# A change to a kernel

A Trainium2 kernel in raw Bass. Each change is traced through the code before it is run; then its result is given, and at the end why.

## The inputs

The reference program's inputs, by name, type and shape:

~~~text
L0_attn_a_x: float32 [2, 2048, 256]
L0_attn_a_gamma: float32 [256]
L0_attn_a_w_qkva: float32 [768, 256]
L0_attn_b_W_q: float32 [256, 1024]
L0_attn_b_W_k: float32 [256, 1024]
L0_attn_b_W_v: float32 [256, 1024]
L0_attn_b_W_o: float32 [1024, 256]
L0_ffn_W1: float32 [1024, 256]
L0_ffn_b1: float32 [1024]
L0_ffn_W2: float32 [256, 1024]
L0_ffn_b2: float32 [256]
~~~

## The kernel

This version passes the check below. Parts that the changes do not touch are left out, as marked.

~~~python
import concourse.bass as bass
from concourse import mybir
from contextlib import ExitStack
FP32 = mybir.dt.float32
FP32R = mybir.dt.float32r
ALU = mybir.AluOpType
ACT = mybir.ActivationFunctionType
START = 1
P = 128
B, T, D = 2, 2048, 256
DC = D // P
BLK = 512
CH = BLK // P
NBLK = T // BLK
TILES = T // P
FF = 1024
FC = FF // P
H, DK = 16, 64
PAIRS = H // 2
CHUNK = P // 2
CHUNKS = T // CHUNK
# ... lines 22 to 25 left out
def hybrid_kernel(nc, x_d, gamma_d, wqkva_d, wq_d, wk_d, wv_d, wo_d, w1_d, b1_d, w2_d, b2_d, out_d):
# ... lines 27 to 30 left out
    with outer:
        def sbuf(stack, name, shape, dtype=FP32):
            return stack.enter_context(nc.sbuf_tensor(name, shape, dtype))
        def semaphores(stack):
# ... lines 35 to 47 left out
            def sem(name):
                used.append(nc.alloc_semaphore(name))
                return used[-1]
# ... lines 51 to 72 left out
        bank = [outer.enter_context(nc.psum_tensor(f"bank{i}", [P, BLK], FP32)) for i in range(8)]
# ... lines 74 to 84 left out
        class LayerNorm:
# ... lines 86 to 117 left out
            def pe_transpose(self, pe, b, n, banks):
                pe.wait_ge(self.normalised[b], START + (n + 1) * CH)
                for k in range(DC):
                    for c in range(CH):
                        last = nc.tensor.transpose(bank[banks[k]][:, c * P:(c + 1) * P],
                                                   self.xn[:, b, c, k * P:(k + 1) * P], ident[:, :])
                    last.then_inc(self.transposed[b], 1)
            def act_high(self, act, b, n, banks, scale=None):
                for k in range(DC):
                    act.wait_ge(self.transposed[b], START + n * DC + k + 1)
                    nc.scalar.activation(self.xhi[:, b, k, :], bank[banks[k]][:, :], ACT.Identity,
                                         scale=1.0 if scale is None else scale[:, k:k + 1])\
                        .then_inc(self.high_done[b], 1)
            def dve_low(self, dve, b, n, banks, scale=None):
                for k in range(DC):
                    dve.wait_ge(self.high_done[b], START + n * DC + k + 1)
                    if scale is None:
                        nc.vector.tensor_tensor(self.xlo[:, b, k, :], bank[banks[k]][:, :],
                                                self.xhi[:, b, k, :].bitcast(FP32), ALU.subtract)\
                            .then_inc(self.low_done[b], 1)
                    else:
                        nc.vector.scalar_tensor_tensor(self.xlo[:, b, k, :], bank[banks[k]][:, :],
                                                       scale[:, k:k + 1], self.xhi[:, b, k, :].bitcast(FP32),
                                                       ALU.mult, ALU.subtract).then_inc(self.low_done[b], 1)
        w2t_again = wv_hi[:, :, :].rearrange("p a b -> p (a b)").rearrange("p (f d) -> p f d", d=D)
        ln = LayerNorm(outer, semaphores(outer)[1])
        wq_loaded = semaphores(outer)[0]("wq_loaded")
        work = -(-nc.sbuf_base // 32) * 32
        def place(name, kb, shape, dtype=FP32):
            return nc.alloc_sbuf_tensor_at(name, shape, dtype, offset=work + kb * 1024)
        wq_hi = place("wq_hi", 24, [P, PAIRS * DC * P], FP32R)
        wq_lo = place("wq_lo", 32, [P, PAIRS * DC * P], FP32R)
        def chunked(x):
            return x[:, :, :, :].rearrange("p s k (q b t) -> p s k q b t", q=4, b=B)
# ... lines 152 to 161 left out
        with ExitStack() as st:
            sem, sems = semaphores(st)
# ... lines 164 to 192 left out
            kv_ready, a_ready, q_ready = sems("A_kv"), sems("A_a"), sems("A_q")
            gate_done, scan_done, carry_done, y_done = sems("A_gate"), sems("A_scan"), sems("A_carry"), sems("A_y")
            y_transposed, x_added, carry_zero = sems("A_yt"), sems("A_xadd"), sem("A_zero")
            XB, KV, AB, QB, YB = (0, 1), (2, 3), 4, 5, (6, 7)
            WAB, SUMB = (2, 3, 4), 6
            WT = 2 * DC * FF // BLK
# ... lines 199 to 276 left out
            def _(pe):
# ... lines 278 to 303 left out
                def project(b, i, h):
# ... lines 305 to 307 left out
                    for what, dst, part, ready in (("kv", KV[h], 1, kv_ready), ("a", AB, 2, a_ready), ("q", QB, 0, q_ready)):
# ... lines 309 to 314 left out
                        for k in range(DC):
                            cols = slice(part * D + h * P, part * D + (h + 1) * P)
# ... lines 317 to 359 left out
            def _(act):
                start_counts(act, ln.high_done, gate_done)
                def step(b, i, first, last):
# ... lines 363 to 368 left out
                    if last:
                        for g in range(b * WT // B, (b + 1) * WT // B):
                            act.wait_ge(wt_ready, g + 1)
                            dst = (w1t if g < WT // 2 else w2t)[:, :, :].rearrange(flat)
                            cols = slice(g % (WT // 2) * BLK, (g % (WT // 2) + 1) * BLK)
# ... lines 374 to 395 left out
            def _(dve):
# ... lines 397 to 476 left out
                for n in range(len(WAB)):
                    dve.wait_ge(wa_high, n + 1)
                    cols = slice(n * D, (n + 1) * D)
# ... lines 480 to 489 left out
        def feed_forward(tag, stage, w1t, w2t):
            with ExitStack() as st:
                sem, sems = semaphores(st)
# ... lines 493 to 495 left out
                h_ready, gelu_done, hhigh_done, hlow_done = sem(f"{tag}_h"), sem(f"{tag}_gelu"), sem(f"{tag}_hhigh"), sem(f"{tag}_hlow")
                out_ready, x_added, b2_added = sems(f"{tag}_out"), sems(f"{tag}_xadd"), sems(f"{tag}_b2")
# ... lines 498 to 502 left out
                XB, HB, OB = (0, 1), (2, 3), ((4, 5), (6, 7))
# ... lines 504 to 558 left out
                def _(pe):
                    start_counts(pe, h_ready, out_ready)
                    def up(b, i, f, first):
                        n = b * FC + f
                        if f == 0:
                            pe.wait_ge(ln.low_done[b], START + (n0 + i + 1) * DC)
                        if not first or n > 1:
                            pe.wait_ge(gelu_done, START + i * (2 * FC) + n - 1)
                        for k in range(DC):
                            w = w1t[:, k, f * P:(f + 1) * P]
                            nc.tensor.matmul(bank[HB[f % 2]][:, :], w, ln.xhi[:, b, k, :], start=(k == 0), stop=False)
                            last = nc.tensor.matmul(bank[HB[f % 2]][:, :], w, ln.xlo[:, b, k, :],
                                                    start=False, stop=(k == DC - 1))
                        last.then_inc(h_ready, 1)
                    def down(b, i, part):
# ... lines 574 to 577 left out
                        dst = bank[OB[b][c // 2]][:, (c % 2) * D:(c % 2 + 1) * D]
# ... lines 579 to 609 left out
                def _(act):
# ... lines 611 to 614 left out
                    def iteration(i, first, last):
                        for b in range(B):
# ... lines 617 to 630 left out
                            if first:
# ... lines 632 to 634 left out
                                for m in range(4):
                                    nc.scalar.copy(split_view(wk_hi, m), raw_view(m)).then_inc(raw_high, 1)
# ... lines 637 to 645 left out
                def _(dve):
                    start_counts(dve, hlow_done, x_added)
                    def add_rows(b, i, j):
# ... lines 649 to 651 left out
                        nc.vector.tensor_tensor(rows(b, i, 2 * j, 2), bank[OB[b][j]][:, :], rows(b, i, 2 * j, 2),
                                                ALU.add).then_inc(x_added[b], 1)
                    def iteration(i, first, last):
                        for b in range(B):
# ... lines 656 to 661 left out
                            for f in range(FC):
# ... lines 663 to 665 left out
                                if f == 1:
                                    if last:
                                        dve.wait_ge(x_added[b], START + 2)
# ... lines 669 to 678 left out
                    def tail():
                        for b in range(B):
                            for k in range(DC):
                                dve.wait_ge(ln.high_done[b], START + (n0 + NBLK) * DC + k + 1)
                                nc.vector.tensor_tensor(chunked(ln.xlo)[:, :, k, :, b, :],
                                                        bank[XB[k]][:, :].rearrange("p (s q t) -> p s q t", s=2, q=4),
                                                        chunked(ln.xhi)[:, :, k, :, b, :].bitcast(FP32), ALU.subtract)\
                                    .then_inc(ln.low_done[b], 1)
                            add_rows(1, NBLK - 1, b)
                    steps(iteration, tail)(dve)
        feed_forward("B", 1, w1t[:, :, :], w2t[:, :, :])
# ... lines 690 to 700 stand in the diff
            state_s = place("state_s", 64, [P, B, PAIRS, DK])
            state_z = place("state_z", 68, [P, B, PAIRS, DK])
            v_all = place("v_all", 72, [P, 2, H * DK])
            ot_hi = place("ot_hi", 80, [P, PAIRS, P], FP32R)
            ot_lo = place("ot_lo", 84, [P, PAIRS, P], FP32R)
            landed = place("landed", 88, [P, 4, PAIRS, 32])
# ... lines 707 to 713 stand in the diff
            lo_s = place("D_lo_s", 64, [P, FC, BLK], FP32R)
            def hidden(n):
                return hidden_all[:, n % 4, :]
# ... lines 717 to 720 left out
            h_ready, gelu_done, hhigh_done, hlow_done = sem("D_h"), sem("D_gelu"), sem("D_hhigh"), sem("D_hlow")
            down_ready, d_xadd, b2_added, stored = sems("D_out"), sems("D_xadd"), sems("D_b2"), sem("D_store")
            mask_zero, mask_full, masks_done, state_zero = sem("C_maskzero"), sem("C_maskfull"), sem("C_masks"), sem("C_zero")
            w1_loaded, w2_loaded = sem("D_w1load"), sem("D_w2load")
            k_ready, k_done, q_ready, q_done = sem("C_k"), sem("C_kd"), sem("C_q"), sem("C_qd")
            v_ready, v_done = sem("C_v"), sem("C_vd")
# ... lines 727 to 752 stand in the diff
                return j // 2 + 1 if j % 2 == 0 and j // 2 + 1 < KQ_BLOCKS else None
# ... lines 754 to 766 stand in the diff
                return 5 if t == 1 else 3
            def to_prepare(i, b):
# ... lines 769 to 772 left out
            def _(sp):
                def save_turned(scratch, tile, ready, saved, count):
                    sp.wait_ge(ready, 2 * (count + 1))
# ... lines 776 to 807 left out
                sp.wait_ge(v_ready, 2 * CHUNKS)
# ... lines 809 to 819 left out
                sp.wait_ge(k_landed, 64 * CHUNKS)
                sp.wait_ge(u_landed, 64 * LAST_STATE)
            @block.gpsimd
            def _(pool):
# ... lines 824 to 841 left out
                for i in range(NBLK):
                    for b in range(B):
                        if i + 1 < NBLK and i + b > 0:
                            ln.pool_rstd(pool, b, nd + i + 1)
                        pool.wait_ge(ln.normalised[b], START + (nd + i + 1) * CH)
                        nc.gpsimd.tensor_tensor(rows(b, i, 0, CH).rearrange("p (n d) -> p n d", d=D),
                                                rows(b, i, 0, CH).rearrange("p (n d) -> p n d", d=D),
                                                b2_sb[:, None, :].to_broadcast([P, CH, D]),
                                                ALU.add).then_inc(b2_added[b], 1)
            @block.tensor
            def _(pe):
                def project(blk, x, w_hi, w_lo, to, ready):
                    if blk >= 4:
                        pe.wait_ge(x_low, 2 * (blk // 2 - 1))
                    slot, cols = blk // 2 % 2, slice(blk % 2 * 2 * P, (blk % 2 + 1) * 2 * P)
                    for e in range(2):
                        dst = bank[to][:, e * 2 * P:(e + 1) * 2 * P]
# ... lines 859 to 862 left out
                    last.then_inc(ready, 1)
                def project_k(blk, x):
                    project(blk, x, wk_hi, wk_lo, k_bank(blk, x), k_ready)
                def project_q(blk, x):
                    project(blk, x, wq_hi, wq_lo, q_bank(blk, x), q_ready)
                def values(j, x):
                    slot, tok, cols = j // 4 % 2, slice(j % 4 * P, (j % 4 + 1) * P), slice(x * BLK, (x + 1) * BLK)
                    dst = bank[v_bank(j, x)][:, :]
                    for k in range(DC):
                        x_hi, x_lo = ln.xhi[:, slot, k, tok], ln.xlo[:, slot, k, tok]
                        nc.tensor.matmul(dst, x_hi, wv_hi[:, k, cols], start=(k == 0), stop=False)
                        nc.tensor.matmul(dst, x_hi, wv_lo[:, k, cols], start=False, stop=False)
                        last = nc.tensor.matmul(dst, x_lo, wv_hi[:, k, cols], start=False, stop=(k == DC - 1))
                    last.then_inc(v_ready, 1)
                def scores_of(j, keys, bank_of, ready):
                    for p in range(PAIRS):
                        for h in range(2):
                            for b in range(B):
                                last = nc.tensor.matmul(bank[bank_of[h]][half(b), p * CHUNK:(p + 1) * CHUNK], keys(p, h, b),
                                                        qt[half(h), j // 2 % 2, p, j % 2, b, :], start=True, stop=True)
                            if p == PAIRS - 1:
                                last.then_inc(ready, 1)
                def by_states(j, b):
                    for p in range(PAIRS):
# ... lines 887 to 908 stand in the diff
                        cols = slice(p * CHUNK, (p + 1) * CHUNK)
                        for b in range(B):
                            for h in range(2):
                                last = nc.tensor.matmul(bank[OB[b]][half(1 - h), cols],
                                                        v_all[half(b), j % 2, p * P + h * DK:p * P + (h + 1) * DK],
# ... lines 914 to 928 stand in the diff
                        for b in range(B):
                            for h in range(2):
                                last = nc.tensor.matmul(bank[ZB[b]][half(h), cols], urow[half(b), p, half(h)],
                                                        v_all[half(b), j % 2, p * P + h * DK:p * P + (h + 1) * DK],
                                                        start=True, stop=True)
                            if p == PAIRS - 1:
                                last.then_inc(z_ready, 1)
                def out_product(i):
                    dst = bank[out_bank(i)][:, 0:D]
# ... lines 938 to 944 left out
                def up(n):
                    b, f = n // FC % 2, n % FC
                    if n == 0:
                        pe.wait_ge(w1_loaded, 16)
                    if f == 0:
                        pe.wait_ge(ln.low_done[b], START + (nd + n // FC // 2 + 1) * DC)
                    if n > 1:
                        pe.wait_ge(gelu_done, n - 1)
                    for k in range(DC):
                        w = w1t_again[:, k, f * P:(f + 1) * P]
                        nc.tensor.matmul(bank[up_bank(n)][:, :], w, ln.xhi[:, b, k, :], start=(k == 0), stop=False)
                        last = nc.tensor.matmul(bank[up_bank(n)][:, :], w, ln.xlo[:, b, k, :], start=False, stop=(k == DC - 1))
                    last.then_inc(h_ready, 1)
                def down(t, part):
                    i, b = t // 2, t % 2
                    if part == 0:
# ... lines 961 to 967 stand in the diff
                            pe.wait_ge(o_low, 2 * CHUNKS)
                    c = part // 2
                    dst = bank[DO[b][c // 2]][:, (c % 2) * D:(c % 2 + 1) * D]
                    for f in range(part % 2 * (FC // 2), (part % 2 + 1) * (FC // 2)):
                        nc.tensor.matmul(dst, hid_hi(b, f)[:, c * P:(c + 1) * P], w2t_again[:, f, :], start=(f == 0), stop=False)
# ... lines 973 to 976 left out
                def prepare(b, n):
                    if b:
                        pe.wait_ge(ln.low_done[0], START + (n + 1) * DC)
                    else:
# ... lines 981 to 1029 stand in the diff
                pe.wait_ge(wq_loaded, 32)
                for x in range(4):
                    project_q(0, x)
                for j in range(CHUNKS):
                    even, blk = j % 2 == 0, q_block(j) or k_block(j)
# ... lines 1035 to 1143 stand in the diff
                pe.wait_ge(v_done, 2 * j)
                pe.wait_ge(b_masked, 2 * j)
                o_by_scores(j - 1)
                up(FC + 2)
# ... lines 1148 to 1150 left out
                for t in range(1, TASKS):
# ... lines 1152 to 1154 left out
                    for f in range(started, FC):
# ... lines 1156 to 1159 left out
                        if target and f == prepare_at(t):
                            if t == 1:
                                pe.wait_ge(x_added, CHUNKS)
# ... lines 1163 to 1168 left out
            def _(act):
                def store_k(blk, x):
# ... lines 1171 to 1173 left out
                    nc.scalar.copy(kt[:, 2 * x:2 * x + 2, :, :, :].rearrange("p n c b t -> p (n c b t)"),
                                   bank[k_bank(blk, x)][:, :]).then_inc(k_done, 1)
                def store_q(blk, x):
                    act.wait_ge(q_ready, 4 * blk + x + 1)
                    nc.scalar.copy(qt[:, blk % 2, 2 * x:2 * x + 2, :, :, :].rearrange("p n c b t -> p (n c b t)"),
                                   bank[q_bank(blk, x)][:, :]).then_inc(q_done, 1)
                def store_v(j, x):
                    act.wait_ge(v_ready, 2 * j + x + 1)
                    nc.scalar.copy(v_all[:, j % 2, x * BLK:(x + 1) * BLK], bank[v_bank(j, x)][:, :]).then_inc(v_done, 1)
# ... lines 1183 to 1191 stand in the diff
                        nc.scalar.copy(ot_hi[:, :, half(b)], bank[OB[b]][:, :].rearrange("p (m t) -> p m t", m=PAIRS))\
                            .then_inc(o_high, 1)
                def store_rows(landed_tile, rows_tile, done):
                    for g in range(2):
                        pairs = slice(g * 4, g * 4 + 4)
                        nc.scalar.copy(rows_tile[:, pairs, :].rearrange("p m (r d) -> p m r d", r=4),
                                       landed_tile[:, :, pairs, :].rearrange("p r m d -> p m r d")).then_inc(done, 1)
# ... lines 1199 to 1205 stand in the diff
                    if j:
                        act.wait_ge(z_ready, 2 * j)
                    store_rows(landed, urow, urow_done)
                def gelu(n):
# ... lines 1210 to 1215 left out
                    nc.scalar.activation(hidden(n), bank[up_bank(n)][:, :], ACT.Gelu, bias=b1_sb[:, f:f + 1]).then_inc(gelu_done, 1)
                def hidden_high(n):
                    act.wait_ge(gelu_done, n + 1)
                    nc.scalar.copy(hid_hi(n // FC % 2, n % FC), hidden(n)).then_inc(hhigh_done, 1)
# ... lines 1220 to 1227 left out
                for j in range(CHUNKS):
                    even, blk = j % 2 == 0, q_block(j) or k_block(j)
# ... lines 1230 to 1245 left out
                        store_u_rows(j - 1)
                    if even:
                        for x in range(2):
# ... lines 1249 to 1254 stand in the diff
                    elif blk:
                        for x in range(2):
# ... lines 1257 to 1272 stand in the diff
                hidden_high(FC + 1)
                hide(FC + 2)
                for t in range(1, TASKS):
                    target = to_prepare(t // 2, t % 2)
                    started = EARLY - FC if t == 1 else 0
                    for f in range(started, FC):
# ... lines 1279 to 1281 left out
                        if target and f == prepare_at(t) + 1:
                            ln.act_high(act, target[0], nd + target[1], DX)
                    hidden_high(t * FC + FC - 1)
            @block.vector
            def _(dve):
# ... lines 1287 to 1293 stand in the diff
                        dve.wait_ge(krow_done, 2 * j)
                    for g in range(2):
                        dve.wait_ge(k_done, 4 * (j // 2) + 2 * g + 2)
                        pairs = slice(g * 4, g * 4 + 4)
                        nc.vector.transpose(k32[:, :, pairs, :],
                                            kt[:, pairs, j % 2, :, :].rearrange("p n b t -> p n (b t)")
# ... lines 1300 to 1313 stand in the diff
                        nc.vector.tensor_tensor(ot_lo[:, :, half(b)], bank[OB[b]][:, :].rearrange("p (m t) -> p m t", m=PAIRS),
                                                ot_hi[:, :, half(b)].bitcast(FP32), ALU.subtract).then_inc(o_low, 1)
                def add_out(i):
# ... lines 1317 to 1321 left out
                    last.then_inc(x_added, 1)
# ... lines 1323 to 1328 left out
                def add_down(t, j):
# ... lines 1330 to 1333 left out
                    nc.vector.tensor_tensor(rows(b, i, 2 * j, 2), bank[DO[b][j]][:, :], rows(b, i, 2 * j, 2),
                                            ALU.add).then_inc(d_xadd[b], 1)
                def normalise_for(b, i):
                    dve.wait_ge(ln.rstd_done[b], START + nd + i + 1)
# ... lines 1338 to 1347 left out
                def chunk_normalise(m):
                    dve.wait_ge(x_rstd, m + 1)
                    if m:
                        dve.wait_ge(x_turned, 2 * m)
# ... lines 1352 to 1354 left out
                                                    ln_rstd[:, b, c:c + 1], ALU.subtract, ALU.mult).then_inc(x_normal, 1)
                def chunk_low(m):
                    slot = m % 2
# ... lines 1358 to 1364 stand in the diff
                for c in range(2):
                    nc.vector.tensor_copy(causal[half(c), :], causal_full[half(c), half(c)]).then_inc(masks_done, 1)
                turn_keys(0)
                dve.wait_ge(masks_done, 2)
# ... lines 1369 to 1380 stand in the diff
                        low(0)
                        low(1)
                    if j == CHUNKS - 1:
                        low(4)
                        low(5)
                        ln.dve_statistics(dve, 0, 1, nd + 1)
# ... lines 1387 to 1393 stand in the diff
                            dve.wait_ge(x_added, 8)
                            ln.dve_statistics(dve, 0, 0, nd)
                        else:
                            chunk_statistics(norm_of(j + 1) - 2)
                    if norm_of(j):
# ... lines 1399 to 1407 left out
                    if not even and j > 1:
                        add_out(j - 2)
                    if j == CHUNKS - 1:
# ... lines 1411 to 1429 stand in the diff
                low(FC + 1)
                low(FC + 2)
                normalise_for(0, 1)
                add_out(CHUNKS - 1)
                ln.dve_statistics(dve, 1, 1, nd + 1)
# ... lines 1435 to 1472 left out
~~~

## The check

Each version is built for the chip and then run in the instruction-level simulator with its race detector on. The run must end, and the outputs must be finite and agree with the reference within bounds. A version can fail by a data race, a semaphore race, a deadlock, NaN or inf, wrong values, a read of memory that it has not written, or a refusal by the build. The simulator fills memory that was never written with NaN and refuses most reads of bytes that still belong to an earlier tile.

## Change 1, to the kernel above

~~~diff
--- before.py
+++ after.py
@@ -690,11 +690,12 @@
         tern.close()
         with ExitStack() as st:
             sem, sems = semaphores(st)
-            sc_a = place("sc_a", 0, [P, 2, PAIRS, CHUNK])
-            sc_b = place("sc_b", 4, [P, 2, PAIRS, CHUNK])
+            sc_and_k = place("sc_and_k", 0, [P, 2, PAIRS, 2, CHUNK])
+            sc_a = sc_and_k[:, 0, :, :, :]
+            krow = sc_and_k[:, 1, :, :, :].rearrange("p m h d -> p m (h d)")
+            sc_b = place("sc_b", 16, [P, 2, PAIRS, CHUNK])
             ut = place("ut", 8, [P, B, PAIRS, CHUNK])
             urow = place("urow", 12, [P, PAIRS, P])
-            krow = place("krow", 16, [P, PAIRS, P])
             k32 = place("k32", 20, [P, 4, PAIRS, 32])
             kt = place("kt", 40, [P, PAIRS, 2, B, CHUNK])
             qt = place("qt", 48, [P, 2, PAIRS, 2, B, CHUNK])
@@ -707,7 +708,7 @@
             hidden_all = place("D_hidden", 92, [P, 4, BLK])
             causal = place("causal", 100, [P, CHUNK])
             causal_full = sc_b[:, 0, 0:2, :].rearrange("p m t -> p (m t)")
-            turned = sc_a[:, :, :, :].rearrange("p h m t -> p (h m t)").rearrange("p (t m d) -> p t m d", t=4, m=PAIRS)
+            turned = sc_a.rearrange("p m h t -> p (m h t)").rearrange("p (t m d) -> p t m d", t=4, m=PAIRS)
             w1t_again = place("D_w1t", 24, [P, DC, FF], FP32R)
             lo_w = place("D_lo_w", 32, [P, FC, BLK], FP32R)
             hi_q = place("D_hi_q", 48, [P, FC, BLK], FP32R)
@@ -727,26 +728,26 @@
             a_ready, a_masked, b_ready, b_masked = sem("C_a"), sem("C_am"), sem("C_b"), sem("C_bm")
             u_ready, ut_done = sem("C_u"), sem("C_ut")
             by_state_done = sem("C_bystate")
-            s_ready, s_added, z_ready, z_added = sem("C_s"), sem("C_sa"), sem("C_z"), sem("C_za")
+            s_added, z_ready, z_added = sem("C_sa"), sem("C_z"), sem("C_za")
             o_ready, o_high, o_low = sem("C_o"), sem("C_oh"), sem("C_ol")
             u_turned, u_saved, u_landed, urow_done = sem("C_uturned"), sem("C_usaved"), sem("C_uland"), sem("C_urow")
             k_turned, k_saved, k_landed, krow_done = sem("C_kturned"), sem("C_ksaved"), sem("C_kland"), sem("C_krow")
             out_ready, x_added = sem("C_out"), sem("C_xadd")
             x_stats, x_moments, x_vare, x_rstd = sem("C_xstats"), sem("C_xmoments"), sem("C_xvare"), sem("C_xrstd")
             x_normal, x_turned, x_high, x_low = sem("C_xnormal"), sem("C_xturned"), sem("C_xhigh"), sem("C_xlow")
-            SB, UB, OB = (0, 1, 2, 3), (4, 5), (6, 7)
-            AB, KB, ZB, BB = (SB[0], SB[1]), (SB[0], SB[1]), (SB[2], SB[3]), (SB[2], SB[3])
+            UB, WB, OB = ((0, 1), (2, 3)), (4, 5), (6, 7)
+            AB, ZB, BB, XB = WB, UB[0], UB[0], (WB[1], WB[0])
             n0 = 2 * NBLK
             nd = n0 + 1
             LAST_STATE = CHUNKS - 1
             LAG = 2
             TASKS = 2 * NBLK
-            DX, DO = UB, ((SB[1], SB[2]), OB)
-            UP_BANK = (SB[0], SB[3], UB[1], UB[0], SB[2], SB[3], SB[0], SB[2])
+            DX, DO = UB[1], (UB[0], OB)
+            UP_BANK = (*WB, *UB[1], *UB[1])
             EARLY, EARLY_PARTS = FC + 3, 2
             block = st.enter_context(nc.Block())
             def up_bank(n):
-                return UP_BANK[n] if n < len(UP_BANK) else (SB[0], SB[3])[n % 2]
+                return UP_BANK[n] if n < len(UP_BANK) else WB[n % 2]
             def half(h):
                 return slice(h * DK, (h + 1) * DK)
             def q_block(j):
@@ -754,13 +755,19 @@
             def k_block(j):
                 return (j + 1) // 2 if j % 2 and (j + 1) // 2 < KQ_BLOCKS else None
             def k_bank(blk, x):
-                return (SB[2], SB[3], SB[0], SB[2])[x] if blk else SB[x]
+                return (*UB[1], *WB)[x] if blk else (*UB[0], *UB[1])[x]
             def q_bank(blk, x):
-                return (SB[0], SB[3], UB[1], UB[0])[x] if blk else (*UB, *OB)[x]
+                return (*WB, *UB[1])[x] if blk else (*WB, *OB)[x]
             def v_bank(j, x):
-                return ((SB[3], UB[0]), (SB[0], UB[1]))[j % 2][x]
+                return (WB, UB[1])[j % 2][x]
             def out_bank(i):
-                return UB[0] if i % 2 else SB[2]
+                if i == CHUNKS - 1:
+                    return UB[1][0]
+                return WB[0] if i % 2 else UB[1][1]
+            def u_cols(p, what, n=1):
+                return slice(p % 4 * P + what * CHUNK, p % 4 * P + (what + n) * CHUNK)
+            def of_bank(b, g, what):
+                return bank[UB[b][g]][:, :].rearrange("p (m w t) -> p m w t", m=4, w=2)[:, :, what, :]
             def norm_of(j):
                 return (j + 3) // 4 if j % 4 == 1 and j > 4 else None
             def prepare_at(t):
@@ -887,22 +894,23 @@
                         cols = slice(p * CHUNK, (p + 1) * CHUNK)
                         for h in range(2):
                             if j < CHUNKS:
-                                last = nc.tensor.matmul(bank[UB[b]][half(h), cols], state_s[half(h), b, p, :],
-                                                 qt[half(h), j // 2 % 2, p, j % 2, b, :],
-                                                 start=(p == 0), stop=False, skip_group_check=True)
+                                last = nc.tensor.matmul(bank[UB[b][p // 4]][half(h), u_cols(p, 0)], state_s[half(h), b, p, :],
+                                                        qt[half(h), j // 2 % 2, p, j % 2, b, :],
+                                                        start=(p % 4 == 0), stop=False, skip_group_check=True)
                             if j:
                                 last = nc.tensor.matmul(bank[OB[b]][half(1 - h), cols], state_z[half(h), b, p, :],
-                                                 qt[half(h), (j - 1) // 2 % 2, p, (j - 1) % 2, b, :],
-                                                 start=(p == 0), stop=False, skip_group_check=True)
+                                                        qt[half(h), (j - 1) // 2 % 2, p, (j - 1) % 2, b, :],
+                                                        start=(p == 0), stop=False, skip_group_check=True)
                     last.then_inc(by_state_done, 1)
-                def u_by_scores(j):
+                def u_and_s(j):
+                    n = 2 if j < LAST_STATE else 1
                     for p in range(PAIRS):
-                        cols = slice(p * CHUNK, (p + 1) * CHUNK)
                         for b in range(B):
                             for h in range(2):
-                                last = nc.tensor.matmul(bank[UB[b]][half(h), cols], krow[half(b), p, half(h)],
-                                                        sc_a[half(b), h, p, :], start=False, stop=True, skip_group_check=True)
-                            if p == PAIRS - 1:
+                                last = nc.tensor.matmul(bank[UB[b][p // 4]][half(h), u_cols(p, 0, n)], krow[half(b), p, half(h)],
+                                                        sc_and_k[half(b), 0:n, p, h, :], start=False, stop=True,
+                                                        skip_group_check=True)
+                            if p % 4 == 3:
                                 last.then_inc(u_ready, 1)
                 def o_by_scores(j):
                     for p in range(PAIRS):
@@ -914,15 +922,6 @@
                                                         sc_b[half(b), h, p, :], start=False, stop=True, skip_group_check=True)
                             if p == PAIRS - 1:
                                 last.then_inc(o_ready, 1)
-                def change_s(j):
-                    for p in range(PAIRS):
-                        cols = slice(p * DK, (p + 1) * DK)
-                        for b in range(B):
-                            for h in range(2):
-                                k = krow[half(b), p, half(h)]
-                                last = nc.tensor.matmul(bank[KB[b]][half(h), cols], k, k, start=True, stop=True)
-                            if p == PAIRS - 1:
-                                last.then_inc(s_ready, 1)
                 def change_z(j):
                     for p in range(PAIRS):
                         cols = slice(p * DK, (p + 1) * DK)
@@ -961,7 +960,6 @@
                         pe.wait_ge(hlow_done, (t + 1) * FC)
                         if t == 0:
                             pe.wait_ge(w2_loaded, 16)
-                            pe.wait_ge(x_added, CHUNKS - 1)
                         if i:
                             pe.wait_ge(d_xadd[b], 2 * i)
                         elif b:
@@ -981,49 +979,38 @@
                         pe.wait_ge(ln.low_done[1], START + n * DC)
                     ln.pe_transpose(pe, b, n, DX)
                 def bs_banks_free(j, b):
-                    if j % 2:
+                    if b == 0:
+                        if j > 1:
+                            pe.wait_ge(z_added, 2 * (j - 1))
+                        elif j:
+                            pe.wait_ge(b_masked, 2 * j)
+                    elif j % 2:
                         if j == CHUNKS - 1:
-                            pe.wait_ge(gelu_done, 4)
+                            pe.wait_ge(gelu_done, 6)
                         else:
-                            pe.wait_ge(q_done, 4 * (q_block(j - 1) + 1))
+                            pe.wait_ge(k_done, 4 * k_block(j) + 2)
                     elif j:
-                        if b == 0 and j > 3:
-                            pe.wait_ge(x_added, j - 2)
-                        if b == 0 and norm_of(j - 1):
-                            if norm_of(j - 1) < 2 * NBLK:
-                                pe.wait_ge(x_low, 2 * (norm_of(j - 1) - 1))
-                            else:
-                                pe.wait_ge(ln.low_done[0], START + (nd + 1) * DC)
-                        if b == 0 and j == CHUNKS:
-                            pe.wait_ge(ln.low_done[1], START + (nd + 1) * DC)
-                        pe.wait_ge(v_done, 2 * j)
-                    else:
-                        pe.wait_ge(q_done, 4)
+                        pe.wait_ge(x_added, j - 1)
                     if j > 1:
                         pe.wait_ge(o_low, 2 * (j - 2) + b + 1)
-                        pe.wait_ge(z_added, 2 * (j - 2) + b + 1)
                 def first_group(j):
                     if 2 <= j <= CHUNKS:
                         pe.wait_ge(urow_done, 2 * (j - 1))
                         pe.wait_ge(b_masked, 2 * j)
                         change_z(j - 2)
                     if j < CHUNKS:
-                        if j:
-                            pe.wait_ge(s_added, 2 * j)
-                            if j % 2 == 0:
-                                pe.wait_ge(v_done, 2 * j)
-                        pe.wait_ge(k_done, 4 * (j // 2 + 1))
-                        pe.wait_ge(q_done, 4 * (j // 2 + 1))
+                        if j % 2:
+                            pe.wait_ge(v_done, 2 * j)
+                        else:
+                            if j > 3:
+                                pe.wait_ge(x_added, j - 2)
+                            if norm_of(j - 1) and norm_of(j - 1) < 2 * NBLK:
+                                pe.wait_ge(x_low, 2 * (norm_of(j - 1) - 1))
+                            elif norm_of(j - 1):
+                                pe.wait_ge(ln.low_done[0], START + (nd + 1) * DC)
+                            pe.wait_ge(k_done, 4 * (j // 2 + 1))
+                            pe.wait_ge(q_done, 4 * (j // 2 + 1))
                         scores_of(j, lambda p, h, b: kt[half(h), p, j % 2, b, :], AB, a_ready)
-                def sb_free(j, x):
-                    if x == 0:
-                        pe.wait_ge(a_masked, 2 * j + 1)
-                    elif j > 1:
-                        pe.wait_ge(z_added, 2 * (j - 2) + x - 1)
-                    elif j == 1:
-                        pe.wait_ge(b_masked, x - 1)
-                    else:
-                        pe.wait_ge(k_done, 4)
                 pe.wait_ge(state_zero, 2)
                 for x in range(4):
                     project_k(0, x)
@@ -1035,109 +1022,85 @@
                     first_group(j)
                     if even:
                         if j > 1:
-                            sb_free(j, 2)
+                            pe.wait_ge(v_done, 2 * j)
                             out_product(j - 2)
                     elif blk:
+                        pe.wait_ge(q_done, 4 * (q_block(j - 1) + 1))
                         for x in range(2):
-                            sb_free(j, 2 + x)
                             project_k(blk, x)
                     else:
-                        for x in range(2):
-                            sb_free(j, 2 + x)
-                            up(4 + x)
+                        pe.wait_ge(gelu_done, 4)
+                        for n in (4, 5):
+                            up(n)
+                    if j:
+                        pe.wait_ge(s_added, 4 * j)
                     for b in range(B):
                         bs_banks_free(j, b)
                         by_states(j, b)
-                    if even:
-                        for x, of in ((0, 0), (1, 3)):
-                            sb_free(j, of)
-                            if blk:
-                                project_q(blk, x)
-                            else:
-                                up(x)
-                    else:
-                        sb_free(j, 0)
-                        if blk:
-                            project_k(blk, 2)
-                            pe.wait_ge(k_done, 4 * blk + 1)
-                            project_k(blk, 3)
+                    for x in range(2):
+                        pe.wait_ge(a_masked, 2 * j + x + 1)
+                        if not blk:
+                            up(x if even else 6 + x)
+                        elif even:
+                            project_q(blk, x)
                         else:
-                            for n in (6, 7):
-                                up(n)
+                            project_k(blk, 2 + x)
                     pe.wait_ge(by_state_done, 2 * (j + 1))
                     pe.wait_ge(krow_done, 2 * (j + 1))
-                    pe.wait_ge(a_masked, 2 * (j + 1))
-                    u_by_scores(j)
-                    if j < LAST_STATE:
+                    u_and_s(j)
+                    if even:
+                        for x in range(2):
+                            if blk:
+                                pe.wait_ge(q_done, 4 * blk + x + 1)
+                            else:
+                                pe.wait_ge(gelu_done, x + 1)
+                            values(j, x)
+                    elif j > 1:
                         if blk:
-                            pe.wait_ge(q_done if even else k_done, 4 * blk + (1 if even else 3))
+                            pe.wait_ge(k_done, 4 * blk + 3)
                         else:
-                            pe.wait_ge(gelu_done, 1)
-                        change_s(j)
-                    if even:
-                        if blk:
-                            pe.wait_ge(q_done, 4 * blk + 2)
-                        else:
-                            pe.wait_ge(gelu_done, 2)
-                        values(j, 0)
-                        pe.wait_ge(ut_done, 2 * j + 1)
-                        values(j, 1)
-                    elif j > 1:
-                        pe.wait_ge(ut_done, 2 * j + 1)
+                            pe.wait_ge(gelu_done, 7)
                         out_product(j - 2)
-                    pe.wait_ge(ut_done, 2 * (j + 1))
-                    if even:
-                        if j > 1:
-                            pe.wait_ge(x_added, j - 1)
-                        pe.wait_ge(v_done, 2 * j + 1)
-                    elif blk:
-                        pe.wait_ge(k_done, 4 * (blk + 1))
-                    else:
-                        pe.wait_ge(gelu_done, FC)
-                    scores_of(j, lambda p, h, b: ut[half(h), b, p, :], BB, b_ready)
                     if j:
                         pe.wait_ge(v_done, 2 * j)
-                        pe.wait_ge(b_masked, 2 * j)
                         o_by_scores(j - 1)
-                    if even:
+                    pe.wait_ge(ut_done, 4 * (j + 1))
+                    if j < LAST_STATE:
+                        pe.wait_ge(s_added, 4 * j + 3)
+                    scores_of(j, lambda p, h, b: ut[half(h), b, p, :], BB, b_ready)
+                    if norm_of(j) or j == CHUNKS - 1:
+                        pe.wait_ge(x_added, j - 1)
                         if blk:
-                            project_q(blk, 2)
+                            pe.wait_ge(k_done, 4 * (blk + 1))
                         else:
-                            up(2)
-                        pe.wait_ge(v_done, 2 * (j + 1))
-                        if blk:
-                            project_q(blk, 3)
-                        else:
-                            up(3)
-                    else:
-                        if j < LAST_STATE:
-                            pe.wait_ge(s_added, 2 * j + 1)
-                        else:
-                            pe.wait_ge(gelu_done, FC - 1)
-                        for x in range(2):
-                            values(j, x)
-                        if norm_of(j) or j == CHUNKS - 1:
-                            pe.wait_ge(x_added, j - 1)
-                            pe.wait_ge(v_done, 2 * (j + 1))
+                            pe.wait_ge(gelu_done, FC)
                         if norm_of(j) == 2 * NBLK:
-                            ln.pe_transpose(pe, 0, nd, DX)
+                            ln.pe_transpose(pe, 0, nd, XB)
                         elif norm_of(j):
                             pe.wait_ge(x_normal, 4 * (norm_of(j) - 1))
                             for k in range(DC):
                                 for c in range(CH):
-                                    last = nc.tensor.transpose(bank[DX[k]][:, c * P:(c + 1) * P],
+                                    last = nc.tensor.transpose(bank[XB[k]][:, c * P:(c + 1) * P],
                                                                ln.xn[:, c // 2, c % 2, k * P:(k + 1) * P], ident[:, :])
                                 last.then_inc(x_turned, 1)
-                        if j == CHUNKS - 1:
-                            ln.pe_transpose(pe, 1, nd, DX)
+                    if j < LAST_STATE:
+                        pe.wait_ge(s_added, 4 * (j + 1))
+                    for x in range(2):
+                        if not even:
+                            values(j, x)
+                        elif blk:
+                            project_q(blk, 2 + x)
+                        else:
+                            up(2 + x)
+                    if j == CHUNKS - 1:
+                        ln.pe_transpose(pe, 1, nd, XB)
                 j = CHUNKS
                 first_group(j)
-                sb_free(j, 2)
+                pe.wait_ge(v_done, 2 * j)
                 out_product(j - 2)
                 for b in range(B):
                     bs_banks_free(j, b)
                     by_states(j, b)
-                sb_free(j, 3)
                 for n in (FC, FC + 1):
                     up(n)
                 pe.wait_ge(by_state_done, 2 * (j + 1))
@@ -1183,9 +1146,10 @@
                 def store_ut(j):
                     if 0 < j <= LAST_STATE:
                         act.wait_ge(u_turned, 2 * j)
-                    for b in range(B):
-                        act.wait_ge(u_ready, 2 * j + b + 1)
-                        nc.scalar.copy(ut[:, b, :, :].rearrange("p m t -> p (m t)"), bank[UB[b]][:, :]).then_inc(ut_done, 1)
+                    for x in range(4):
+                        g, b = x // 2, x % 2
+                        act.wait_ge(u_ready, 4 * j + x + 1)
+                        nc.scalar.copy(ut[:, b, 4 * g:4 * g + 4, :], of_bank(b, g, 0)).then_inc(ut_done, 1)
                 def high(i):
                     for b in range(B):
                         act.wait_ge(o_ready, 2 * i + b + 1)
@@ -1199,7 +1163,7 @@
                 def store_k_rows(j):
                     act.wait_ge(k_landed, 64 * (j + 1))
                     if j:
-                        act.wait_ge(s_ready, 2 * j)
+                        act.wait_ge(u_ready, 4 * j)
                     store_rows(k32, krow, krow_done)
                 def store_u_rows(j):
                     act.wait_ge(u_landed, 64 * (j + 1))
@@ -1249,6 +1213,14 @@
                             store_v(j, x)
                     if j:
                         high(j - 1)
+                    if norm_of(j) == 2 * NBLK:
+                        ln.act_high(act, 0, nd, XB)
+                    elif norm_of(j):
+                        m, slot = norm_of(j) - 2, norm_of(j) % 2
+                        for k in range(DC):
+                            act.wait_ge(x_turned, 2 * m + k + 1)
+                            nc.scalar.copy(chunked(ln.xhi)[:, slot, k, :, :, :].rearrange("p q b t -> p b q t"),
+                                           bank[XB[k]][:, :].rearrange("p (b q t) -> p b q t", b=B, q=4)).then_inc(x_high, 1)
                     if not even:
                         for x in range(2):
                             store_v(j, x)
@@ -1257,16 +1229,8 @@
                             store_q(blk, 2 + x)
                     else:
                         hide(2, 3)
-                    if norm_of(j) == 2 * NBLK:
-                        ln.act_high(act, 0, nd, DX)
-                    elif norm_of(j):
-                        m, slot = norm_of(j) - 2, norm_of(j) % 2
-                        for k in range(DC):
-                            act.wait_ge(x_turned, 2 * m + k + 1)
-                            nc.scalar.copy(chunked(ln.xhi)[:, slot, k, :, :, :].rearrange("p q b t -> p b q t"),
-                                           bank[DX[k]][:, :].rearrange("p (b q t) -> p b q t", b=B, q=4)).then_inc(x_high, 1)
                     if j == CHUNKS - 1:
-                        ln.act_high(act, 1, nd, DX)
+                        ln.act_high(act, 1, nd, XB)
                 hide(FC)
                 gelu(FC + 1)
                 high(CHUNKS - 1)
@@ -1287,7 +1251,7 @@
                 def mask_scores(j, to, bank_of, ready, masked):
                     for h in range(2):
                         dve.wait_ge(ready, 2 * j + h + 1)
-                        nc.vector.tensor_tensor(to[:, h, :, :], bank[bank_of[h]][:, :].rearrange("p (m t) -> p m t", m=PAIRS),
+                        nc.vector.tensor_tensor(to(h), bank[bank_of[h]][:, :].rearrange("p (m t) -> p m t", m=PAIRS),
                                                 causal[:, None, :].to_broadcast([P, PAIRS, CHUNK]), ALU.mult).then_inc(masked, 1)
                 def turn_keys(j):
                     if j:
@@ -1300,14 +1264,20 @@
                                             .rearrange("p n (t i) -> p t n i", i=32)).then_inc(k_turned, 1)
                 def turn_u(j):
                     for b in range(B):
-                        dve.wait_ge(ut_done, 2 * j + b + 1)
+                        dve.wait_ge(ut_done, 4 * j + b + 3)
                         nc.vector.transpose(turned[:, 2 * b:2 * b + 2, :, :],
                                             ut[:, b, :, :].rearrange("p m (t i) -> p t m i", i=32)).then_inc(u_turned, 1)
-                def add_state(state, banks, ready, added, j):
+                def add_z(j):
                     for b in range(B):
-                        dve.wait_ge(ready, 2 * j + b + 1)
-                        dst = state[:, b, :, :].rearrange("p m d -> p (m d)")
-                        nc.vector.tensor_tensor(dst, bank[banks[b]][:, :], dst, ALU.add).then_inc(added, 1)
+                        dve.wait_ge(z_ready, 2 * j + b + 1)
+                        dst = state_z[:, b, :, :].rearrange("p m d -> p (m d)")
+                        nc.vector.tensor_tensor(dst, bank[ZB[b]][:, :], dst, ALU.add).then_inc(z_added, 1)
+                def add_s(j):
+                    for x in range(4):
+                        g, b = x // 2, x % 2
+                        dve.wait_ge(u_ready, 4 * j + x + 1)
+                        dst = state_s[:, b, 4 * g:4 * g + 4, :]
+                        nc.vector.tensor_tensor(dst, of_bank(b, g, 1), dst, ALU.add).then_inc(s_added, 1)
                 def out_low(i):
                     for b in range(B):
                         dve.wait_ge(o_high, 2 * i + b + 1)
@@ -1358,7 +1328,7 @@
                     for k in range(DC):
                         dve.wait_ge(x_high, 2 * m + k + 1)
                         nc.vector.tensor_tensor(chunked(ln.xlo)[:, slot, k, :, :, :].rearrange("p q b t -> p b q t"),
-                                                bank[DX[k]][:, :].rearrange("p (b q t) -> p b q t", b=B, q=4),
+                                                bank[XB[k]][:, :].rearrange("p (b q t) -> p b q t", b=B, q=4),
                                                 chunked(ln.xhi)[:, slot, k, :, :, :].rearrange("p q b t -> p b q t").bitcast(FP32),
                                                 ALU.subtract).then_inc(x_low, 1)
                 dve.wait_ge(mask_full, 1)
@@ -1369,12 +1339,12 @@
                 for j in range(CHUNKS):
                     even = j % 2 == 0
                     if j > 1:
-                        add_state(state_z, ZB, z_ready, z_added, j - 2)
+                        add_z(j - 2)
                     else:
                         dve.wait_ge(state_zero, 2)
                     if 0 < j <= LAST_STATE:
                         dve.wait_ge(u_saved, 16 * j)
-                    mask_scores(j, sc_a, AB, a_ready, a_masked)
+                    mask_scores(j, lambda h: sc_a[:, :, h, :], AB, a_ready, a_masked)
                     if even and j > 1:
                         add_out(j - 2)
                     if j == CHUNKS - 2:
@@ -1387,7 +1357,7 @@
                     if j + 1 < CHUNKS:
                         turn_keys(j + 1)
                     if j < LAST_STATE:
-                        add_state(state_s, KB, s_ready, s_added, j)
+                        add_s(j)
                         turn_u(j)
                     if norm_of(j + 1):
                         if norm_of(j + 1) == 2 * NBLK:
@@ -1411,19 +1381,17 @@
                         normalise_for(1, 0)
                     if j:
                         out_low(j - 1)
-                    if j:
-                        dve.wait_ge(o_ready, 2 * j)
-                    mask_scores(j, sc_b, BB, b_ready, b_masked)
+                    mask_scores(j, lambda h: sc_b[:, h, :, :], BB, b_ready, b_masked)
                     if j == CHUNKS - 2:
                         low(2)
                         low(3)
                     if norm_of(j) == 2 * NBLK:
-                        ln.dve_low(dve, 0, nd, DX)
+                        ln.dve_low(dve, 0, nd, XB)
                     elif norm_of(j):
                         chunk_low(norm_of(j) - 2)
                     if j == CHUNKS - 1:
-                        ln.dve_low(dve, 1, nd, DX)
-                add_state(state_z, ZB, z_ready, z_added, CHUNKS - 2)
+                        ln.dve_low(dve, 1, nd, XB)
+                add_z(CHUNKS - 2)
                 add_out(CHUNKS - 2)
                 low(FC)
                 out_low(CHUNKS - 1)
~~~

### Trace

**Step 1. Hunks in order.**
- Placement: `sc_and_k` (8 KiB at 0) holds `sc_a` and `krow`; `sc_b` moves to 16; `turned` views `sc_a`.
- Banks: `UB=((0,1),(2,3))`, `WB=AB=(4,5)`, `OB=(6,7)`, `ZB=BB=(0,1)`, `XB=(5,4)`, `DX=(2,3)`, `DO=((0,1),(6,7))`; `s_ready` goes.
- `k_bank`, `q_bank`, `v_bank`, `out_bank` are remapped; `u_cols` and `of_bank` are new.
- `by_states` and `u_and_s` interleave u and s columns; `change_s` goes.
- `down` loses `x_added`; `bs_banks_free`, `first_group` and the PE loop are reordered.
- ACT: `store_ut` in four parts, `store_k_rows` waits `u_ready`, the norm copy moves earlier.
- DVE: `add_z`, `add_s`, new `turn_u` counts, and the `o_ready` wait is dropped.

**Step 2. Space and views.** `sc_and_k` is 2·8·2·64·4 = 8192 bytes, 0 to 8 KiB. `ut` is 8–12, `urow` 12–16, `sc_b` 16–20, `k32` 20–24. Nothing overlaps. `krow` merges adjacent h and d, so `krow[half(b), p, half(h)]` holds the same bytes as `sc_and_k[half(b), 1, p, h, :]`. `sc_a` becomes m-major, and both its mask writer and `u_and_s` use that order.

**Step 3. Do the s columns start clean?** `by_states` has `start=(p % 4 == 0)`, so the first matmul into each UB bank clears that bank's bits on the quadrants of `half(h)`; p=1..3 then write only `u_cols(p, 0)`. The Trainium skill's PSUM page says a matmul without the first flag adds where the bit is set and overwrites where it is clear. `u_and_s` therefore adds to u and overwrites s in one instruction. Its output is 128 columns and its moving operand is 2×64. At j=31, n=1, and `add_s` is not called. Values hold.

**Step 4. Order of `u_ready`.** Increments come at p=3 (b=0, b=1), then p=7 (b=0, b=1), so x=2g+b, as in `g, b = x // 2, x % 2`. `turn_u` b=0 waits `4 * j + b + 3`, after x=0 and x=2, which are both halves of `ut[:, 0]`. It overwrites m=0..3 of `sc_a`, whose readers finished earlier. Matmuls complete in order according to the TensorE page. For b=1 the count is 4j+4, the end of the group.

**Step 5. Rewrites of `krow`, `sc_a` and `ut`.** `store_k_rows(j)` waits `u_ready, 4 * j`, so every earlier `u_and_s` has ended. `mask_scores(j)` waits `u_saved, 16 * j` before refilling `sc_a`. `store_ut(j)` waits `u_turned, 2 * j`, and its `u_ready` follows the earlier BB scores on PE. These orders close.

**Step 6. Dropped `o_ready` wait before `sc_b`.** PE now issues `o_by_scores(j - 1)` before `scores_of(j, ..., BB, b_ready)`. The mask's `b_ready` wait covers the reads. So does `out_low(j - 1)`, through `o_high`. The dropped `b_masked` wait before `o_by_scores` is supplied by `first_group` for j≥2 and `bs_banks_free(1,0)` for j=1.

**Step 7. Banks 0 and 1.** At j=0 they hold `project_k`, closed by `k_done, 4`. At j=1 they hold the old BB scores, closed by `b_masked, 2`. At j=16: `change_z(14)` follows `b_masked, 32`, `by_states` follows `z_added, 30`, and the BB scores follow `ut_done, 68` and `s_added, 67`. That 67 covers x=0 and x=2, exactly banks 0 and 1. At j=32, `z_added, 62` frees them for `DO[0]`. The removed `x_added` in `down` guarded banks (1,2), and `out_product(30)` now sits in bank 3.

**Step 8. Banks 2 and 3.** Even j=16: `v_done, 32` precedes `out_product(14)` into bank 3, and `x_added, 15` precedes `by_states(16,1)`. `s_added, 68` precedes `project_q(blk, 2)`. Odd j=17: `q_done` precedes `project_k(blk, 0)`, and `k_done, 4 * k_block(j) + 2` precedes `by_states`. At j=31, `gelu_done` 4 and 6 do the same work. `out_product(31)` takes bank 2 after `v_done, 64`; DX's first transposes wait `x_added, CHUNKS`.

**Step 9. Banks 4 and 5.** Odd j: `v_done, 2 * j` frees them for AB, then `a_masked` for `project_k(blk, 2 + x)`, then `k_done, 4 * blk + 3` for `out_product`, then `x_added, j - 1` and `k_done, 4 * (blk + 1)` for XB. Even j: `x_added, j - 2`, `x_low` or `low_done[0]`, and `k_done` precede AB. After the loop, `up(8)` goes to bank 4 and itself waits `ln.low_done[1]`, the reader of the last XB transposes. `up(6)` and `up(7)` fall through to WB.

**Step 10. OB and states.** `o_low, 2 * (j - 2) + b + 1` frees OB. State reads need `s_added, 4 * j` and `z_added, 2 * (j - 1)`; both precede `by_states`. Updates wait for a later PE signal.

**Step 11. Does any engine wait in a ring?** At j=30 PE needs `x_added, 29`; DVE does `add_out(28)` straight after the mask and before `low(0)`. At j=31 `up(4)` needs `gelu_done, 4`; ACT's `hide(2, 3)` closes j=30, and `up(2)` needs `s_added, 124` from `add_s(30)`. At j=29 ACT's order (high, norm copy, `store_v`) matches PE's. The ACT lines holding `store_k` and `hide(4..)` are left out. No printed ring appears.

**Step 12. ACT and DVE on one UB bank.** `store_ut` waits `u_ready, 4 * j + x + 1` and reads `of_bank(b, g, 0)`. `add_s` waits the same count and reads `of_bank(b, g, 1)`. Nothing orders the two: for x=0 both read bank 0 on all partitions. The PSUM page says that a ScalarE read beside a VectorE read of one bank and quadrant raises a collision on the chip. It is a pair of reads on disjoint columns, so neither can change the other's bytes; only a detector that counts read pairs as bank conflicts would object. Elsewhere in the printed code ACT and DVE reads of one bank are ordered, for instance through `o_high`, `x_high` or `high_done`, but there the data already require it. PE meanwhile writes other banks, so no write is involved. This stays open.

**Step 13. Operand rules.** `add_s` has one PSUM input, which the PSUM page allows. `of_bank` and the `state_s` slice are both [128, 4, 64]. `store_k_rows` writes SBUF only. XB is rebound only in the outer function, and `feed_forward` has its own.

**Step 14. Weighing.** Banks, counts, accumulate bits and orders all close on printed lines. The riskiest new access is the s half inside the u banks: `start=(p % 4 == 0)` closes its values, and `s_added, 4 * j + 3` and `s_added, 4 * (j + 1)` its reuse. The concurrent ACT and DVE reads of step 12 are the one real hazard, met at j=0 if reads are checked against reads. With no write in the pair, a pass is the likelier forecast, and a bank conflict is the runner-up.

Verdict before the run: it passes the check (chance of passing: 66 in 100).

### Result

The version failed with a data race.

~~~text
PsumBankConflict: PSUM bank conflict (core 0): Activation READ(bank0) and the earlier DVE READ(bank0) both use PSUM bank 0, partitions 0-31, and nothing orders them: the earlier instruction is DVE instruction #464 and engine Activation is only synchronized with DVE instructions through #461.
Prior Instruction I-16840 : DVE TensorTensor wait:S[C_u]>=1 out=[dt.float32@state_s_3155_set:[[1024, 128], [1, 256]]] in=[dt.float32@bank0_set+64:[[512, 128], [128, 4], [1, 64]], dt.float32@state_s_3155_set:[[1024, 128], [1, 256]]] op=AluOpType.add  update:S[C_sa]++1
Current Instruction I-15401 : ACT TensorCopy wait:S[C_u]>=1 out=[dt.float32@ut_3150_set:[[1024, 128], [1, 256]]] in=[dt.float32@bank0_set:[[512, 128], [128, 4], [1, 64]]]  update:S[C_ut]++1
  Fil
~~~

## Trying a fix

Step 12 found it: instruction I-15401 is `store_ut` on ACT, I-16840 is `add_s` on DVE, and both read bank 0 behind `wait:S[C_u]>=1`. A repair can order the pair; `ut_done` at the same part number does so for all four banks.

~~~diff
--- before.py
+++ after.py
@@ -1276,5 +1276,5 @@
                     for x in range(4):
                         g, b = x // 2, x % 2
-                        dve.wait_ge(u_ready, 4 * j + x + 1)
+                        dve.wait_ge(ut_done, 4 * j + x + 1)
                         dst = state_s[:, b, 4 * g:4 * g + 4, :]
                         nc.vector.tensor_tensor(dst, of_bank(b, g, 1), dst, ALU.add).then_inc(s_added, 1)
~~~

Part x of `store_ut` reads the bank that part x of `add_s` reads, and its `ut_done` follows `u_ready`, so the matmul stays ordered too. No ring arises: PE passes `ut_done, 4 * (j + 1)` before it needs `s_added` above 4j, and `turn_u` already waited for ACT. The remaining risk is a second fault hidden so far, perhaps in the left-out ACT order; a pass is likelier. Chance of passing: 82 in 100.

The patched version passed the check.

The run confirms the order: the check accepts each `add_s` read behind the `store_ut` copy of the same part. The patch cures the fault: the two reads of one bank must be apart, and it puts the copy first, where the bank rule would allow either order. The joint matmul in `u_and_s` stays. The lines in which ACT calls `store_ut` are left out, so that no ring arises rests on the run and not on the printed code alone. No other printed place needs the same mend. The patched version was not run on a chip.

## Why change 1 failed

The rule is on the PSUM page of the Trainium skill: it goes by bank × quadrant, counts a ScalarE read against a VectorE read, and holds for disjoint columns too.

Before the change u lay in banks 4 and 5 and s in `KB`, banks 0 and 1, so the two drains never shared a bank. On a chip, overlapping reads raise `PSUM_COLLISION`, and colliding readers mostly get wrong data.

The trace in hindsight. Step 12 quoted both waits and cited the page, then set the pair aside because "neither can change the other's bytes" and left it "open". That weighs bytes, while the cited page weighs bank × quadrant and measured wrong data in colliding reads. So "only a detector that counts read pairs as bank conflicts would object" is false: the chip objects too. With that rule, the step's own "Nothing orders the two" already settled the question. Step 14 repeated the slip with "no write in the pair", after calling it "the one real hazard". Its claim that "orders all close on printed lines" is false as well, since step 12 had found a pair that nothing orders.

Two deciding closings hold. In step 9, `up(8)` has b=1 and f=0, so it does wait `ln.low_done[1]`. In step 7, a count of 67 at j=16 includes x=0 and x=2, which serve b=0 and so banks 0 and 1.

To carry over. When a change packs two results into the same 32-partition quadrant of one PSUM bank and different engines drain them, check that something orders the two drains, even if both only read and their columns are disjoint.
